# A change to a kernel

A Trainium2 kernel in raw Bass. Each change is traced through the code before it is run; then its result is given, and at the end why.

## The inputs

From the reference program:

~~~python
kernel_name = 'mk_early_fusion_embed_d2_tok_img768_r4_dc90ab'
~~~

The reference program's inputs, by name, type and shape:

~~~text
x: float32 [8, 3, 128, 128]
x_txt: int32 [8, 77]
mask_BS_i2_0: int32 [8, 77]
L0_tok_gamma: float32 [3840]
L0_tok_beta: float32 [3840]
L0_tok_W: float32 [3840, 192]
L0_tok_b: float32 [192]
L0_txt_token_table: float32 [8000, 192]
L0_txt_segm_table: float32 [3, 192]
L0_attn_W_qkv: float32 [192, 576]
L0_attn_W_proj: float32 [192, 192]
L0_attn_b_proj: float32 [192]
L0_attn_gamma: float32 [192]
L0_attn_beta: float32 [192]
L0_attn_random_features: float32 [64, 16]
L0_ffn_router_w: float32 [8, 192]
L0_ffn_w1: float32 [8, 512, 192]
L0_ffn_w2: float32 [8, 192, 512]
L1_attn_W_attn: float32 [192, 576]
L1_attn_W_proj: float32 [192, 192]
L1_ffn_gate_w: float32 [8, 192]
L1_ffn_w1: float32 [8, 512, 192]
L1_ffn_w2: float32 [8, 192, 512]
L1_ffn_w3: float32 [8, 512, 192]
L1_ffn_ws1: float32 [512, 192]
L1_ffn_ws2: float32 [192, 512]
L1_ffn_ws3: float32 [512, 192]
~~~

## The kernel

This version passes the check below. Parts that the changes do not touch are left out, as marked.

~~~python
from contextlib import ExitStack
import numpy as np
import concourse.bass as bass
from concourse import mybir
ALU = mybir.AluOpType
ACT = mybir.ActivationFunctionType
F32 = mybir.dt.float32
BF16 = mybir.dt.bfloat16
I32 = mybir.dt.int32
AX = mybir.AxisListType.X
B, SIDE, PATCH, CH = 8, 128, 16, 3
NP_ = (SIDE // PATCH) ** 2
VOCAB, NSEG = 8000, 3
NS = 77
C = 192
HC = C // 2
NH, DH, M = 12, 16, 64
NE, HID = 8, 512
# ... lines 19 to 27 left out
IT = B * NP_ // 128
NTOK = B * (NP_ + NS)
NT = -(-NTOK // 128)
ROWS = [min(128, NTOK - 128 * t) for t in range(NT)]
OFF = [128 * t for t in range(NT)]
# ... lines 33 to 35 left out
BOFF = [128 * t for t in range(IT)] + [IT * 128 + NS * b for b in range(B)]
CHUNK = [(0, 512, (0, 1, 2, 3)), (512, 512, (4, 5, 6, 7)), (1024, NTOK - 1024, (8,))]
TEXT_FIRST = [CHUNK[1], CHUNK[2], CHUNK[0]]
PAIR = 2 * (DH + 1)
NK = NP_ + NS
SPANS = [(0, [64 * b for b in range(B)], NP_), (512, [512 + NS * b for b in range(4)], NS),
         (512 + 4 * NS, [512 + NS * b for b in range(4, B)], NS)]
CHUNK1 = [(0, 512, 4), (512, 4 * NS, -(-(512 + 4 * NS) // 128)), (512 + 4 * NS, 4 * NS, NT)]
EPS = 1e-5
TOK = dict(x=(0, NJ * 512), x2=(4096, NJ * 512), w=(8192, NG * NJ * C), weff=(15872, NJ * (C + 1)), seg=(17416, TT * C),
           pos=(18376, TT * C), sums=(19336, 512 + 2 * C), part=(20232, 128))
A0 = dict(qT=(0, 2 * NTOK), kT=(2280, 2 * NTOK), sqk=(4560, 2 * NTOK), sqq=(24936, 2 * NTOK), kvn=(0, B * 6 * 32), kvd=(1536, B * 6 * 42), sel=(3552, 4 * C), qp=(4560, 6 * NTOK),
# ... lines 48 to 54 stand in the diff
MB = dict(xs=(0, 2 * (C + 1)), xsT=(386, 4 * 128), act=(898, 2 * HID), hT=(1922, 2 * HID), ys=(2946, 2 * C),
          back=(3330, 2 * NT * C), sh=(3330, 3 * HT * 512), sa=(9474, 2 * 512))
CAP = 128
NSLOT = (2 * NTOK + NE * (CAP - 1)) // CAP
# ... lines 59 to 62 left out
def build(nc, d, out):
    with ExitStack() as ctx:
        def sb(name, shape, dt=F32):
            return ctx.enter_context(nc.sbuf_tensor(name, shape, dt))
        def sem(name):
            return ctx.enter_context(nc.semaphore(name))
        arena = sb("arena", [128, ARENA])
        def at(place):
            return arena[:, place[0]:place[0] + place[1]]
        PS = ctx.enter_context(nc.psum_tensor("PS", [128, 8, 512], F32))
        H = sb("H", [128, NT, C])
        xnd = sb("xnd", [128, NT, C + 1])
        xn = xnd[:, :, 0:C]
        xnT = sb("xnT", [HC, 2, NTOK])
# ... lines 77 to 80 left out
        ident = sb("ident", [128, 128])
        identb = sb("identb", [128, 128], BF16)
# ... lines 83 to 86 left out
        mult = sb("mult", [KP, NJ])
# ... lines 88 to 91 left out
        bd = sb("bd", [HC, 2 * M])
        nbd = sb("nbd", [HC, 2 * M])
        wproj0 = sb("wproj0", [128, 2, C])
        rows3 = sb("rows3", [128, 3, C])
# ... lines 96 to 102 stand in the diff
        rt = sb("rt", [128, 6, NT, NE])
        rs = sb("rs", [128, 6, NT])
        run = sb("run", [128, 3, NE])
        cw = sb("cw", [128, 3, NT])
# ... lines 107 to 116 left out
        ld_tokc, ld_const, ld_ids, ld_a0, ld_moe, ld_a1 = (
            sem(n) for n in ("ld_tokc", "ld_const", "ld_ids", "ld_a0", "ld_moe", "ld_a1"))
        ld_x = [sem(f"ld_x{c}") for c in range(NCH)]
        ld_w = [sem(f"ld_w{c}") for c in range(NCH)]
        ld_e = [sem("ld_e0"), sem("ld_e1")]
        ld_sh, ld_blank, slots_zero = sem("ld_sh"), sem("ld_blank"), sem("slots_zero")
        gathered, idx_set = sem("gathered"), sem("idx_set")
        stored = sem("stored")
        ones_set, lg_set, v_ones0, v_ones1, kv_zero = (sem(n) for n in ("ones_set", "lg_set", "v_ones0", "v_ones1", "kv_zero"))
        x2_done, fold0, folded, strip_ps, strip_sb, tok_ps, sg_sb, tok_h, text_h = (
            sem(n) for n in ("x2_done", "fold0", "folded", "strip_ps", "strip_sb", "tok_ps", "sg_sb", "tok_h", "text_h"))
        mult_set, var_in, rs_out, mhalf_set = (sem(n) for n in ("mult_set", "var_in", "rs_out", "mhalf_set"))
        xn_ready = [sem(f"xn_ready{k}") for k in range(4)]
        tp_ps, tp_out = sem("tp_ps"), sem("tp_out")
        qk_ps, qk_sq, qk_out = (sem(n) for n in ("qk_ps", "qk_sq", "qk_out"))
        v_ps, v_out, ph_ps, ph_out, kv_ps, kv_top, kv_low = (sem(n) for n in ("v_ps", "v_out", "ph_ps", "ph_out", "kv_ps", "kv_top", "kv_low"))
        den_ps, den_sb, rden_set, bc_ps = (sem(n) for n in ("den_ps", "den_sb", "rden_set", "bc_ps"))
        o0_ps, den_out, att0, y0_ps, y0_out, xnb, yn, hb, h1 = (
            sem(n) for n in ("o0_ps", "den_out", "att0", "y0_ps", "y0_out", "xnb", "yn", "hb", "h1"))
        lg_ps = [sem(f"lg_ps{k}") for k in range(2)]
        rt_in = [sem(f"rt_in{k}") for k in range(2)]
        rt_exp = [sem(f"rt_exp{k}") for k in range(2)]
        masks_set = sem("masks_set")
        imp_in, imp_ps, imp_read = sem("imp_in"), sem("imp_ps"), sem("imp_read")
        rank_ps, sel_in, placed = ([sem(f"{n}{k}") for k in range(2)] for n in ("rank_ps", "sel_in", "placed"))
        u_ps, u_act, g_out = sem("u_ps"), sem("u_act"), sem("g_out")
        ysh_ps, ysh_acc = sem("ysh_ps"), sem("ysh_acc")
        sent_a, sent_b, sent, rows_set, dest_set = (
            [sem(f"{n}{k}") for k in range(2)] for n in ("sent_a", "sent_b", "sent", "rows_set", "dest_set"))
        xs_in = [[sem(f"xs_in{k}_{z}") for z in range(2)] for k in range(2)]
        ys_out = [[sem(f"ys_out{k}_{z}") for z in range(2)] for k in range(2)]
        xt_ps, xt_sb, up_ps, up_act, up_sb, ht_ps, ht_sb, dn_ps, dn_sb, added = (
            [sem(f"{n}{k}") for k in range(2)] for n in ("xt_ps", "xt_sb", "up_ps", "up_act", "up_sb", "ht_ps", "ht_sb",
# ... lines 150 to 157 stand in the diff
        wt = at(TOK["w"]).rearrange("p (c g j n) -> p c g j n", c=NCH, g=NG, j=JC)
        weff = at(TOK["weff"])[0:KP].rearrange("p (j n) -> p j n", j=NJ)
        seg = at(TOK["seg"]).rearrange("p (b n) -> p b n", b=TT)
        pos = at(TOK["pos"]).rearrange("p (b n) -> p b n", b=TT)
# ... lines 162 to 170 left out
        v0i = at(A0["vi"]).rearrange("p (t r b z e) -> p t r b z e", t=IT, r=6, b=2, z=2)
        v0i_flat = at(A0["vi"]).rearrange("p (t r n) -> p t r n", t=IT, r=6)
        kvn, kvd = (at(A0[n]).rearrange("p (b r c) -> p b r c", b=B, r=6) for n in ("kvn", "kvd"))
        sel = at(A0["sel"]).rearrange("p (q n) -> p q n", q=4)
        rden = at(A0["rden"]).rearrange("p (k n) -> p k n", k=2)
        qm = at(A1["q"])[0:HC].rearrange("p (z h n) -> p z h n", z=2, h=2)
# ... lines 177 to 183 stand in the diff
        cst = at(A1["cst"])
        own_img = cst[0:HC, 0:128]
# ... lines 186 to 192 stand in the diff
        xs = at(MB["xs"]).rearrange("p (z n) -> p z n", z=2)
        xsT = at(MB["xsT"])[0:HC].rearrange("p (z c n) -> p z c n", z=2, c=2)
        hact = at(MB["act"]).rearrange("p (z n) -> p z n", z=2)
        hT = at(MB["hT"]).rearrange("p (z i n) -> p z i n", z=2, i=HT)
# ... lines 197 to 205 left out
        NEED = [sum(BOFF[b] < OFF[t] + ROWS[t] for b in range(NB)) for t in range(NT)]
        UNITS = [(t, None, h) for t in range(IT) for h in range(2)] + [(None, b, h) for b in range(B) for h in range(2)]
        IMG_UNITS = 2 * IT
        AFTER_UNITS = len(UNITS)
        def parts_by(u):
# ... lines 211 to 223 stand in the diff
        PHI = [("k", t) for t in BTILES] + [("qt", 2 * h + u) for h in range(2) for u in range(2)] + [("qi", h) for h in range(2)]
        QTEXT = 8
        QK_BANK = [4 + n % 2 for n in range(QTEXT)] + list(range(4))
        QK = [(c, s, h) for c in TEXT_FIRST for s in range(2) for h in range(2)]
        TP_XN0, TP_XN1, TP_XN2, TP_ATT1, TP_XN3 = 0, NT, 2 * NT, 3 * NT, 3 * NT + NORMED
# ... lines 229 to 238 left out
        def _(sp):
            def load_expert(k, e, dst=None):
                w = arena[:, WBASE[k] + e * ES[k]:WBASE[k] + (e + 1) * ES[k]] if dst is None else dst[:]
                done = ld_e[k] if dst is None else ld_sh
                n = 2 * HID * (1 + k)
                sp.dma_start(w[0:HC, 0:n], d[f"m{k}_w1"][e]).then_inc(done, 16)
                sp.dma_start(w[:, n:], d[f"m{k}_w2"][e]).then_inc(done, 16)
# ... lines 246 to 285 left out
            for k in range(2):
                sp.dma_start(Xs[k].rearrange("(j p) c -> p j c", p=CAP),
                             blank[:].unsqueeze(1).broadcast_to([128, NSLOT, C + 1])).then_inc(slots_zero, 16)
# ... lines 289 to 302 left out
            sp.dma_start(cst, d["cst"]).then_inc(ld_a1, 16)
# ... lines 304 to 306 left out
            sp.wait_ge(y1_ps, NT)
# ... lines 308 to 310 left out
            for t in TILES:
                sp.wait_ge(added[1], 2 * (t - t % 3) + 3 + t % 3 + 1)
                sp.dma_start(out[OFF[t]:OFF[t] + ROWS[t], :], H[0:ROWS[t], t, :]).then_inc(stored, 16)
            sp.wait_ge(stored, 16 * NT)
        @block.gpsimd
        def _(pool):
            steps = [0]
            def step(ins):
                steps[0] += 1
                ins.then_inc(pool_step, 1)
                pool.wait_ge(pool_step, steps[0])
# ... lines 322 to 327 left out
            def rsqrt_tiles(tiles):
                rsqrt(ROWS[tiles[0]], slice(tiles[0], tiles[0] + len(tiles)))
# ... lines 330 to 355 left out
            for n, t in enumerate(TILES_TF):
                P = ROWS[t]
                pool.wait_ge(tp_ps, TP_XN0 + n + 1)
                pool.tensor_tensor(out=xn[0:P, t, :], in0=xn[0:P, t, :], in1=rows3[0:P, 0, :], op=ALU.add).then_inc(xnb, 1)
                pool.tensor_tensor(out=H[0:P, t, :], in0=H[0:P, t, :], in1=rows3[0:P, 2, :], op=ALU.add).then_inc(hb, 1)
# ... lines 361 to 364 left out
            def dispatch(k):
                pool.wait_ge(slots_zero, 32)
                for c, tiles, done in ((0, TILES[:SENT_A], sent_a), (0, TILES[SENT_A:], sent_b), (1, TILES[:SENT_A], sent),
# ... lines 368 to 370 left out
                    for t in tiles:
                        pool.indirect_dma_start(out=Xs[k], out_offset=bass.IndirectOffsetOnAxis(ap=place[0:ROWS[t], c, t:t + 1], axis=0),
                                                in_=xnd[0:ROWS[t], t, :], in_offset=None).then_inc(done[k], 16)
# ... lines 374 to 392 left out
            for tiles in LATE:
                rsqrt_tiles(tiles)
            dispatch(0)
            pool.memset(at((A1["vi"][0], A1["vi"][1] + A1["vz"][1])), 0.0).then_inc(v_ones1, 1)
            pool.memset(negm, 0.0).then_inc(v_ones1, 1)
            slots(0)
            for _, _, tiles in CHUNK:
                rsqrt_tiles(tiles)
# ... lines 401 to 408 stand in the diff
            slots(1)
        @block.scalar
        def _(act):
            A = nc.scalar.activation
            def tp_evac(n, t, dst, bank=None):
                off, P = t if isinstance(t, tuple) else (OFF[t], ROWS[t])
                act.wait_ge(tp_ps, n + 1)
                A(dst[:, :, off:off + P], PS[0:HC, 6 + n % 2 if bank is None else bank, 0:256].rearrange("p (h n) -> p h n", h=2)[:, :, 0:P],
                  ACT.Copy).then_inc(tp_out, 1)
            act.wait_ge(ld_tokc, 48)
            A(weff[:, :, C:C + 1], mult[:].unsqueeze(2), ACT.Copy).then_inc(mult_set, 1)
            for c in range(NCH):
                js = slice(JC * c, JC * c + JC)
                act.wait_ge(ld_x[c], 16)
                A(x2[:, js, :], xT[:, js, :], ACT.Square).then_inc(x2_done, 1)
                act.wait_ge(ld_w[c], 16)
                for jj in range(JC):
                    j = JC * c + jj
                    A(weff[:, j, 0:C], wt[:, c, 0, jj, :], ACT.Copy, scale=gb[:, 0, 0, j:j + 1]).then_inc(fold0, 1)
            act.wait_ge(strip_ps, 1)
            A(x2sum, PS[:, 5, :], ACT.Copy).then_inc(strip_sb, 1)
            act.wait_ge(strip_ps, 2)
            A(wsum.rearrange("p (u n) -> p u n", u=2), PS[:, 6:8, 0:C], ACT.Copy).then_inc(strip_sb, 1)
            act.wait_ge(tok_ps, 2)
            A(sgbw[:], PS[:, 4, 0:2 * C], ACT.Copy).then_inc(sg_sb, 1)
            for n, t in enumerate(TILES_TF[:TT]):
                tp_evac(TP_XN0 + n, t, xnT)
            def squared(n):
                (off, N, _), s, h = QK[n]
                if n < QTEXT:
                    act.wait_ge(qk_ps, n + 1)
                    src = PS[0:HC, QK_BANK[n], 0:N]
                    A(qkT[s][:, h, off:off + N], src, ACT.Copy).then_inc(qk_out, 1)
# ... lines 442 to 444 left out
                A(sq[s][:, h, off:off + N], src, ACT.Square).then_inc(qk_sq, 1)
            def values(n):
                t = BTILES[n]
                act.wait_ge(v_ps, n + 1)
                if t >= IT:
                    A(v0[0:NS, t - IT, :, 0:DH], PS[0:NS, 6 + n % 2, 0:C].rearrange("p (h e) -> p h e", h=NH),
                      ACT.Copy).then_inc(v_out, 1)
                else:
                    for bb in range(2):
                        rows = slice(64 * bb, 64 * bb + 64)
                        A(v0i[rows, t, :, bb, :, 0:DH], PS[rows, 6 + n % 2, 0:C].rearrange("p (r z e) -> p r z e", r=6, z=2),
                          ACT.Copy).then_inc(v_out, 1)
            def features(n):
# ... lines 458 to 460 left out
                if kind == "k":
                    P = BROWS[r]
                    A(kp[0:P, r, :].rearrange("p (h i n) -> p i h n", h=2, i=3),
                      PS[0:P, b0:b0 + 3, 0:4 * M].rearrange("p i (h n) -> p i h n", h=2), ACT.Exp).then_inc(ph_out, 1)
                elif kind == "qt":
                    h, off = r // 2, 512 + 4 * NS * (r % 2)
                    A(qp[:, 3 * h:3 * h + 3, off:off + 4 * NS], PS[:, b0:b0 + 3, 0:4 * NS], ACT.Exp).then_inc(ph_out, 1)
                else:
                    A(qp[:, 3 * r:3 * r + 3, 0:512], PS[:, b0:b0 + 3, :], ACT.Exp).then_inc(ph_out, 1)
# ... lines 470 to 485 left out
            for t in range(IT):
# ... lines 487 to 489 left out
                A(kvn[rows, 2 * t:2 * t + 2, :, DH:2 * DH].rearrange("p b r c -> p r b c"), num, ACT.Copy).then_inc(kv_low, 1)
                A(kvd[rows, 2 * t:2 * t + 2, :, 11:12].rearrange("p b r c -> p r b c"), ksum, ACT.Copy).then_inc(kv_low, 1)
            act.wait_ge(den_ps, 1)
            A(rden[:, 0, :], PS[:, 6, 0:2 * NK], ACT.Copy, bias=float(M) * 1e-6).then_inc(den_sb, 1)
            for s, (_, places, w) in enumerate(SPANS):
                N = len(places) * w
                act.wait_ge(bc_ps, s + 1)
                A(den[:, s, 0, 0:N], PS[:, BC_BANK[s], 0:N], ACT.Copy).then_inc(den_out, 1)
                A(den[0:64, s, 1, 0:N], PS[64:128, 3 + s, 0:N], ACT.Copy).then_inc(den_out, 1)
            def turned_rows(k, j, z):
# ... lines 500 to 502 left out
                A(xsT[:, z, :, :], PS[0:HC, 6, 0:256].rearrange("p (c n) -> p c n", c=2), ACT.Copy).then_inc(xt_sb[k], 1)
            def activate(k, j, z):
# ... lines 505 to 508 left out
                A(hact[:, z, :], PS[:, bank, :], ACT.Silu).then_inc(up_act[k], 1)
            def result(k, j, z, round_):
# ... lines 511 to 513 left out
                A(ys[:, z, :], PS[:, 7, 0:C], ACT.Copy).then_inc(dn_sb[k], 1)
# ... lines 515 to 540 left out
            def route_exp(k):
                act.wait_ge(rt_in[k], 1)
                A(rt[:, 0], rt[:, 0], ACT.Exp).then_inc(rt_exp[k], 1)
            for t in TILES:
                tp_evac(TP_XN1 + t, t, xnT)
            route_exp(0)
            slots(0)
            done = 0
            for c, (off, N, need) in enumerate(CHUNK1):
                for t in TILES[done:need]:
                    tp_evac(TP_XN2 + t, t, xnT)
                done = need
                for h in range(2):
                    act.wait_ge(q1_ps, 4 * c + h + 1)
                    for z in range(2):
                        A(qm[:, z, h, off:off + N], PS[0:HC, h, 0:N], ACT.Copy, scale=qmask[:, z:z + 1]).then_inc(q1_act, 1)
            act.wait_ge(v_ones1, 2)
            for n in range(2 * B):
                act.wait_ge(v1_ps, n + 1)
                b, src = n % B, PS[:, 4 + n % 2, 0:C]
                if n < B:
                    for z in range(2):
                        rows = slice(64 * z, 64 * z + 64)
                        A(vi[rows, b, :, DH * z:DH * z + DH], src[rows, 0:HC].rearrange("p (r e) -> p r e", e=DH),
                          ACT.Copy).then_inc(v1_out, 1)
                else:
                    A(vz[0:NS, b].rearrange("p r (z e) -> p z r e", z=2)[:, :, :, 0:DH],
                      src[0:NS].rearrange("p (z r e) -> p z r e", z=2, e=DH), ACT.Copy).then_inc(v1_out, 1)
            def turned_max(u):
                P = 128 if u < IMG_UNITS else NS
# ... lines 571 to 592 stand in the diff
                N = CHUNK[n // HT][1]
                act.wait_ge(u_ps, n + 1)
                if n >= 2:
                    act.wait_ge(g_out, n - 1)
                A(sa[:, n % 2, 0:N], PS[:, 2 * (n % 2), 0:N], ACT.Silu).then_inc(u_act, 1)
            shared(0)
            for t in TILES[NORMED:]:
                tp_evac(TP_XN3 + t - NORMED, t, xnT)
# ... lines 601 to 605 left out
        def _(dve):
            V = nc.vector
            steps, norms = [0], [0]
            def step(ins):
                steps[0] += 1
                ins.then_inc(dve_step, 1)
                dve.wait_ge(dve_step, steps[0])
            def tile_stats(tiles, src, ready):
                P = ROWS[tiles[0]]
# ... lines 615 to 622 left out
            def ln_power(tiles):
                P, t0, n = ROWS[tiles[0]], tiles[0], len(tiles)
                dve.wait_ge(dve_step, steps[0])
                V.tensor_scalar(rstd[0:P, 0, t0:t0 + n], mv[0:P, t0:t0 + n, 1], EPS, None, ALU.add).then_inc(var_in, 1)
# ... lines 627 to 629 left out
            def tile_scale(tiles, src, done):
                P = ROWS[tiles[0]]
                for t in tiles:
                    V.tensor_scalar(xn[0:P, t, :], src[0:P, t, :], mv[0:P, t, 0:1], rstd[0:P, 1, t:t + 1],
                                    ALU.subtract, ALU.mult).then_inc(done, 1)
# ... lines 635 to 653 left out
            for c in range(NCH):
                dve.wait_ge(ld_w[c], 16)
                for g in range(1, NG):
                    for jj in range(JC):
# ... lines 658 to 662 left out
                        V.scalar_tensor_tensor(out=weff[:, j, 0:C], in0=wt[:, c, g, jj, :], scalar=gb[:, 0, g, j:j + 1],
                                               in1=weff[:, j, 0:C], op0=ALU.mult, op1=ALU.add).then_inc(folded, 1)
            dve.wait_ge(ld_const, 32)
            dve.wait_ge(gathered, 32 * TT)
            for P, b in ((128, slice(0, TT - 1)), (ROWS[-1], slice(TT - 1, TT))):
                step(V.tensor_tensor(out=seg[0:P, b], in0=seg[0:P, b], in1=pos[0:P, b], op=ALU.add))
                t = slice(IT + b.start, IT + b.stop)
                V.tensor_tensor(out=H[0:P, t, :], in0=H[0:P, t, :], in1=seg[0:P, b], op=ALU.add).then_inc(text_h, 1)
            layernorm(CHUNK[1:], H, lambda t: dve.wait_ge(text_h, 2), xn_ready[0])
# ... lines 672 to 676 left out
            V.tensor_scalar(rstd[:, 0, 0:IT], tst[:, 2, :], EPS, None, ALU.add).then_inc(var_in, 1)
# ... lines 678 to 682 left out
            for t in range(IT):
                step(V.scalar_tensor_tensor(out=H[:, t, :], in0=PS[:, t, 0:C], scalar=rstd[:, 1, t:t + 1],
                                            in1=sgbw[:, C:2 * C], op0=ALU.mult, op1=ALU.add))
                V.scalar_tensor_tensor(out=H[:, t, :], in0=sgbw[:, 0:C], scalar=tst[:, 4, t:t + 1],
                                       in1=H[:, t, :], op0=ALU.mult, op1=ALU.add).then_inc(tok_h, 1)
            layernorm(CHUNK[:1], H, lambda t: dve.wait_ge(tok_h, t + 1), xn_ready[0])
# ... lines 689 to 708 left out
            def projected0(t):
                P = ROWS[t]
                dve.wait_ge(y0_ps, t + 1)
                V.tensor_tensor(out=xn[0:P, t, :], in0=PS[0:P, 3 * (t % 2), 0:C], in1=xn[0:P, t, :], op=ALU.add).then_inc(y0_out, 1)
# ... lines 713 to 717 left out
            def affine(tiles):
# ... lines 719 to 721 left out
                for t in tiles:
                    dve.wait_ge(yn, t + 1)
                    V.scalar_tensor_tensor(out=H[0:P, t, :], in0=xn[0:P, t, :], scalar=rstd[0:P, 1, t:t + 1], in1=H[0:P, t, :],
                                           op0=ALU.mult, op1=ALU.add).then_inc(h1, 1)
# ... lines 726 to 776 left out
            def route_pick(k):
# ... lines 778 to 787 left out
                V.tensor_tensor(out=rt[:, 4], in0=rt[:, 2], in1=rt[:, 3], op=ALU.add).then_inc(sel_in[k], 1)
# ... lines 789 to 791 left out
            def route_place(k):
# ... lines 793 to 796 left out
                c0 = NE * NT + NE
# ... lines 798 to 818 left out
            def second_rows(k, half):
                ts = (slice(0, SENT_A), slice(SENT_A, NT))[half]
                dve.wait_ge((sent_a, sent_b)[half][k], 16 * (ts.stop - ts.start))
                V.tensor_scalar(xnd[:, ts, C], token[:, ts], float(CHOICE), None, ALU.add).then_inc(rows_set[k], 1)
            def route_weights(k):
                if k == 0:
                    dve.wait_ge(imp_ps, 1)
                    V.tensor_reduce(out=run[:, 0, :], in_=PS[:, 5, 0:NT * NE].rearrange("p (t e) -> p e t", t=NT),
                                    axis=AX, op=ALU.add).then_inc(imp_read, 1)
# ... lines 828 to 866 left out
            def combine(k, tiles):
                for c in range(2):
                    for n, t in enumerate(tiles):
# ... lines 870 to 874 left out
                        V.scalar_tensor_tensor(out=H[0:P, t, :], in0=yback[0:P, c, t, :], scalar=cw[0:P, c, t:t + 1],
                                               in1=H[0:P, t, :], op0=ALU.mult, op1=ALU.add).then_inc(added[k], 1)
# ... lines 877 to 892 left out
            layernorm(CHUNK, H, combine_and_wait, xn_ready[2])
            dve.wait_ge(ld_a1, 64)
            for c, (off, N, _) in enumerate(CHUNK1):
                for h in range(2):
                    dve.wait_ge(q1_ps, 4 * c + 2 + h + 1)
                    bs, ks = (slice(0, B), slice(0, NP_)) if c == 0 else (slice(4 * c - 4, 4 * c), slice(NP_, NK))
                    dst = kT1[:, h, :].rearrange("p (b n) -> p b n", b=B)[:, bs, ks]
                    V.tensor_copy(dst, PS[0:HC, 2 + h, 0:N].rearrange("p (b n) -> p b n", n=ks.stop - ks.start)).then_inc(q1_dve, 1)
            def row_max(u):
                P, w = (128, NP_) if u < IMG_UNITS else (NS, NK)
                dve.wait_ge(s_ps, u + 1)
                if u >= 2:
                    dve.wait_ge(nt_ps, u - 1)
                V.tensor_reduce(out=negm[0:P, u % 2, :].rearrange("p (i n) -> p i n", i=3)[:, :, 0:2],
                                in_=PS[0:P, 0:3, 0:2 * w].rearrange("p i (z n) -> p i z n", z=2), axis=AX, op=ALU.max,
                                negate=True).then_inc(mx_set, 1)
            def divide(u):
                t, b, h = UNITS[u]
                dve.wait_ge(o1_ps, u + 1)
                off, N = (BOFF[t], 128) if t is not None else (BOFF[IT + b], NS)
                if u >= 2:
                    dve.wait_ge(att1, u - 1)
                step(V.reciprocal(rec[:, u % 2, 0:N], PS[0:HC, 6 + u % 2, 128:128 + N]))
                V.tensor_tensor(out=attT1[:, h, off:off + N], in0=PS[0:HC, 6 + u % 2, 0:N], in1=rec[:, u % 2, 0:N],
                                op=ALU.mult).then_inc(att1, 1)
            def h3_in(t):
                dve.wait_ge(h3, t + 1)
# ... lines 920 to 929 stand in the diff
                    ln_power(POWER_AT[u])
                if u in SCALE_AT:
                    if SCALE_AT[u] in [tiles[0] for tiles in POWER_AT.values()]:
# ... lines 933 to 943 stand in the diff
                for n in range(HT * s + first, HT * s + first + count):
                    dve.wait_ge(u_act, n + 1)
                    V.tensor_tensor(out=shT[:, s, n % HT, 0:N], in0=sa[:, n % 2, 0:N], in1=PS[:, 2 * (n % 2) + 1, 0:N],
                                    op=ALU.mult).then_inc(g_out, 1)
            def add_shared(s):
                for t in CHUNK[s][2]:
                    P = ROWS[t]
                    dve.wait_ge(ysh_ps, t + 1)
                    V.tensor_tensor(out=H[0:P, t, :], in0=PS[0:P, 4 + t % 2, 0:C], in1=H[0:P, t, :], op=ALU.add).then_inc(ysh_acc, 1)
# ... lines 953 to 971 left out
        def _(pe):
            mm = nc.tensor.matmul
            def turn(n, t, src, rows=None, bank=None):
                if bank is not None:
                    pass
                elif n >= 2:
                    pe.wait_ge(tp_out, n - 1)
                P = rows or ROWS[t]
                for h in range(2):
                    last = nc.tensor.transpose(PS[0:HC, 6 + n % 2 if bank is None else bank, 128 * h:128 * h + P], src[0:P, t, h * HC:(h + 1) * HC],
                                               ident[0:P, 0:P])
                last.then_inc(tp_ps, 1)
# ... lines 984 to 1023 left out
            def query_key(n):
                (off, N, _), s, h = QK[n]
                pe.wait_ge(tp_out, TP_XN0 + (4, 5, 9)[n // 4])
# ... lines 1027 to 1084 left out
            for t in range(IT):
# ... lines 1086 to 1090 left out
                for r in range(6):
                    f, c0 = r * 128, 2 * PAIR * r
# ... lines 1093 to 1095 left out
                    for bb in range(2):
                        b, c1 = 2 * t + bb, c0 + PAIR * bb
# ... lines 1098 to 1151 left out
            def logits(k, base, turned):
                def route(t):
                    pe.wait_ge(tp_out, base + t - turned + 1)
# ... lines 1155 to 1168 left out
            def summed(bank, col, rows, src, last_sem):
# ... lines 1170 to 1172 left out
                if last_sem is not None:
# ... lines 1174 to 1251 left out
            n, done = 0, 0
            for ci, (off, N, need) in enumerate(CHUNK1):
                for t in TILES[done:need]:
                    pe.wait_ge(xn_ready[2], t + 1)
                    turn(TP_XN2 + t, t, xn)
                done = need
                pe.wait_ge(tp_out, TP_XN2 + need)
                for s in range(2):
                    for h in range(2):
                        if ci >= 1:
                            if s == 0:
                                pe.wait_ge(q1_act, 2 * (ci - 1) + h + 1)
                            else:
                                pe.wait_ge(q1_dve, 2 * (ci - 1) + h + 1)
                        for c in range(2):
                            last = mm(PS[0:HC, n % 4, 0:N], wat[:, c, s * C + h * HC:s * C + (h + 1) * HC], xnT[:, c, off:off + N],
# ... lines 1268 to 1270 left out
            for n in range(2 * B):
# ... lines 1272 to 1277 left out
                for p0, off, w, c0, N in parts:
                    for c in range(2):
                        last = mm(bank[p0:p0 + w, 0:N], xnT[:, c, off:off + w], wat[:, c, 2 * C + c0:2 * C + c0 + N],
                                  start=(c == 0), stop=(c == 1))
# ... lines 1282 to 1295 stand in the diff
                            if t is not None:
                                p0, P, qoff, koff = 64 * k, NP_, BOFF[t] + 64 * k, NK * (2 * t + k)
                            else:
                                p0, P, qoff, koff = 0, NS, BOFF[IT + b], NK * b
                            last = mm(PS[p0:p0 + P, i, w * z:w * z + w], three(qm, i)[:, z, h, qoff:qoff + P],
                                      three(kT1, i)[:, h, koff:koff + w], start=False, stop=True, skip_group_check=True)
                last.then_inc(s_ps, 1)
# ... lines 1303 to 1311 stand in the diff
                    pe.wait_ge(s_exp, parts_by(u - 1))
                pe.wait_ge(nt_sb, u + 1)
                P = 128 if t is not None else NS
# ... lines 1315 to 1323 stand in the diff
                                qoff, koff = BOFF[t] + 64 * k, NK * (2 * t + k)
                                last = mm(PS[64 * z:64 * z + 64, 3 + i, 64 * k:64 * k + 64], three(kT1, i)[:, h, koff:koff + NP_],
                                          three(qm, i)[:, z, h, qoff:qoff + NP_], start=False, stop=True, skip_group_check=True)
                else:
                    qoff, koff = BOFF[IT + b], NK * b
                    for z in range(2):
                        for i in range(3):
                            mm(PS[0:NS, 3 + i, NS + NS * z:2 * NS + NS * z], three(own_txt, i)[:, z, :], three(negT, i)[:, u % 2, 0:NS],
# ... lines 1332 to 1401 stand in the diff
                off, N, _ = CHUNK[s]
                for n in range(HT * s + first, HT * s + first + count):
                    if n >= 2:
                        pe.wait_ge(g_out, n - 1)
                    for q in range(2):
                        for c in range(2):
                            last = mm(PS[:, 2 * (n % 2) + q, 0:N], wsh1[q][:, c, (n % HT) * 128:(n % HT) * 128 + 128],
                                      xnT[:, c, off:off + N], start=(c == 0), stop=(c == 1))
                    last.then_inc(u_ps, 1)
            def out_shared(s):
                pe.wait_ge(g_out, HT * s + HT)
                for t in CHUNK[s][2]:
                    P, o = ROWS[t], OFF[t] - CHUNK[s][0]
# ... lines 1415 to 1420 left out
            pe.wait_ge(tp_out, TP_XN3)
            hidden_shared(0, 0, 1)
            pe.wait_ge(h3, NT)
# ... lines 1424 to 1435 left out
def arrange(x, x_txt, mask_BS_i2_0, L0_tok_gamma, L0_tok_beta, L0_tok_W, L0_tok_b, L0_txt_token_table, L0_txt_segm_table,
# ... lines 1437 to 1466 left out
    pos = np.where(np.arange(C) % 2 == 0, np.sin(ang), np.cos(ang)).astype(f)
# ... lines 1468 to 1472 left out
    a["ids"] = np.concatenate([in_tiles(v.reshape(-1)) for v in (x_txt, mask_BS_i2_0)], 1)
# ... lines 1474 to 1492 left out
    a["rows3"] = np.stack([np.broadcast_to(v, (128, C)) for v in (L0_attn_b_proj, L0_attn_gamma, L0_attn_beta)], 1)
    a["rw"] = np.stack([halves(L0_ffn_router_w.T), halves(L1_ffn_gate_w.T)], 1)
    a["rank"] = np.broadcast_to(np.arange(NE, 0, -1).astype(f), (128, NE))
    wv = np.asarray(L1_attn_W_attn)[:, 2 * C:].reshape(C, NH // 2, 2, DH).transpose(0, 2, 1, 3).reshape(C, C)
    a["wat"] = halves(np.concatenate([np.asarray(L1_attn_W_attn)[:, :2 * C], wv], 1))
    a["wproj1"] = halves(L1_attn_W_proj)
# ... lines 1499 to 1506 stand in the diff
    one_img = np.where(row[:, None] // NP_ == np.arange(32)[None, :] // DH, 1.0, 0.0)
    one_txt = np.broadcast_to(np.arange(32)[None, None, :] // DH == np.arange(2)[None, :, None], (128, 2, 32)).reshape(128, 64)
    a["cst"] = np.concatenate([own_img, own_txt, one_img, one_txt, ci, ct, cit, ctt], 1).astype(f)
    def up(w):
        return halves(w.T).reshape(HC, 2 * HID)
    def down(w):
        return np.asarray(w).T.reshape(HT, 128, C).transpose(1, 0, 2).reshape(128, HT * C)
    a["m0_w1"] = np.stack([up(L0_ffn_w1[e]) for e in range(NE)])
    a["m0_w2"] = np.stack([down(L0_ffn_w2[e]) for e in range(NE)])
# ... lines 1516 to 1518 left out
    a["m1_w1"] = np.stack([np.concatenate([up(g1[e]), up(g3[e])], 1) for e in range(NE + 1)])
    a["m1_w2"] = np.stack([down(w) for w in g2])
    row = [(np.arange(NE * NT) % NT != 0), np.ones(NE), np.tile(CAP * np.arange(MAXT), NE), np.arange(NSLOT)]
    row = np.broadcast_to(np.concatenate(row).astype(f), (128, NE * NT + NE + NE * MAXT + NSLOT))
    token = 128 + np.arange(128, dtype=f)[:, None] + 128 * np.arange(NT, dtype=f)[None, :]
    a["blank"] = np.concatenate([np.zeros((128, C), f), np.arange(128, dtype=f)[:, None]], 1)
    a["routec"] = np.concatenate([row, token, np.triu(np.ones((128, 128), f), 1)], 1)
    return a
def kernel(**inputs):
# ... lines 1528 to 1541 left out
    return np.concatenate([got[:B * NP_].reshape(B, NP_, C), got[B * NP_:].reshape(B, NS, C)], 1)
~~~

## The check

Each version is built for the chip and then run in the instruction-level simulator with its race detector on. The run must end, and the outputs must be finite and agree with the reference within bounds. A version can fail by a data race, a semaphore race, a deadlock, NaN or inf, wrong values, a read of memory that it has not written, or a refusal by the build. The simulator fills memory that was never written with NaN and refuses most reads of bytes that still belong to an earlier tile.

## Change 1, to the kernel above

~~~diff
--- before.py
+++ after.py
@@ -48,7 +48,7 @@
           kp=(11328, NB * NH * M), attTa=(11328, NTOK), den=(12456, 3 * 2 * 512), rden=(15528, 2 * 2 * NK), v=(20544, B * NH * 17),
           vi=(22176, IT * 6 * 2 * PAIR), attTb=(23808, NTOK))
 A1 = dict(q=(0, 4 * NTOK), kT=(4512, 2 * NTOK), vi=(6800, B * 6 * 32), vz=(8336, B * 6 * 96), attT=(12944, 2 * NTOK),
-          pT=(15200, 2 * 9 * NS), negm=(16586, 2 * HC), negT=(16778, 2 * 128), rec=(17034, 2 * 128), cst=(17290, 128 + 2 * NS + 32 + 64 + 2 * NK))
+          pT=(15200, 3 * 9 * NS), negm=(17279, 2 * HC), negT=(17471, 2 * 128), rec=(17727, 2 * 128), cst=(17983, 128 + 2 * NS + 32 + 64 + 2 * NK))
 ES = (2 * HID + HT * C, 4 * HID + HT * C)
 ARENA = A0["attTb"][0] + A0["attTb"][1] + 6 * ES[0]
 WBASE = (ARENA - NE * ES[0], ARENA - NE * ES[1])
@@ -96,7 +96,7 @@
         wat = sb("wat", [HC, 2, 3 * C])
         wproj1 = sb("wproj1", [HC, 2, C])
         qmask = sb("qmask", [HC, 2])
-        cmask = sb("cmask", [128, 2 * NK], BF16)
+        cmask = sb("cmask", [128, NK], BF16)
         rw = sb("rw", [HC, 2, 2, NE])
         rank = sb("rank", [128, NE])
         lg = sb("lg", [128, NT, NE])
@@ -150,8 +150,8 @@
                                                          "dn_ps", "dn_sb", "added"))
         back = [sem(f"back{t}") for t in range(NT)]
         q1_ps, q1_act, q1_dve, v1_ps, v1_out = (sem(n) for n in ("q1_ps", "q1_act", "q1_dve", "v1_ps", "v1_out"))
-        s_ps, mx_set, nt_ps, nt_sb, st_ps, s_exp, o1_ps, att1, y1_ps, h3 = (
-            sem(n) for n in ("s_ps", "mx_set", "nt_ps", "nt_sb", "st_ps", "s_exp", "o1_ps", "att1", "y1_ps", "h3"))
+        s_ps, mx_set, nt_ps, nt_sb, st_ps, s_exp, p_mask, o1_ps, att1, y1_ps, h3 = (
+            sem(n) for n in ("s_ps", "mx_set", "nt_ps", "nt_sb", "st_ps", "s_exp", "p_mask", "o1_ps", "att1", "y1_ps", "h3"))
         dve_step, pool_step = sem("dve_step"), sem("pool_step")
         xT = at(TOK["x"])[0:KP].rearrange("p (j n) -> p j n", j=NJ)
         x2 = at(TOK["x2"])[0:KP].rearrange("p (j n) -> p j n", j=NJ)
@@ -177,7 +177,7 @@
         kT1 = at(A1["kT"])[0:HC].rearrange("p (h n) -> p h n", h=2)
         vi = at(A1["vi"]).rearrange("p (b r e) -> p b r e", b=B, r=NH // 2)
         vz = at(A1["vz"]).rearrange("p (b r e) -> p b r e", b=B, r=NH // 2)
-        pT = at(A1["pT"]).rearrange("p (u n) -> p u n", u=2)
+        pT = at(A1["pT"]).rearrange("p (u n) -> p u n", u=3)
         negm = at(A1["negm"]).rearrange("p (u n) -> p u n", u=2)
         negT = at(A1["negT"])[0:HC].rearrange("p (u n) -> p u n", u=2)
         rec = at(A1["rec"])[0:HC].rearrange("p (u n) -> p u n", u=2)
@@ -186,7 +186,9 @@
         own_txt = cst[0:HC, 128:128 + 2 * NS].rearrange("p (z n) -> p z n", z=2)
         one_img = cst[:, 128 + 2 * NS:160 + 2 * NS]
         one_txt = cst[0:NS, 160 + 2 * NS:224 + 2 * NS].rearrange("p (z n) -> p z n", z=2)
-        cmaskf = cst[:, 224 + 2 * NS:]
+        cmaskf = cst[:, 224 + 2 * NS:224 + 2 * NS + NK]
+        keep_img = cst[:, 224 + 2 * NS + NK:224 + 2 * NS + NK + NP_]
+        keep_txt = cst[0:NS, 224 + 2 * NS + NK + NP_:]
         attT1 = at(A1["attT"])[0:HC].rearrange("p (h n) -> p h n", h=2)
         tri = routec[:, NE * NT + NE + NE * MAXT + NSLOT + NT:]
         token = routec[:, NE * NT + NE + NE * MAXT + NSLOT:NE * NT + NE + NE * MAXT + NSLOT + NT]
@@ -211,13 +213,13 @@
             return min(u + 1, IMG_UNITS) + 2 * max(0, u + 1 - IMG_UNITS)
         def done_by(t):
             return 2 * NEED[t]
-        PROJECT_AT = {4: 0, 6: 1, 8: 2, 10: 3, 14: 4, 18: 5, 20: 6, 24: 7, 25: 8}
+        PROJECT_AT = {5: 0, 7: 1, 9: 2, 11: 3, 15: 4, 19: 5, 21: 6, 25: 7, 26: 8}
         STEPS = max(PROJECT_AT) + 1
-        STATS_AT = {5: 0, 7: 1, 9: 2, 11: 3, 15: 4, 19: 5}
-        POWER_AT = {11: [0, 1, 2, 3], 19: [4, 5]}
-        SCALE_AT = {12: 0, 13: 1, 15: 2, 16: 3, 21: 4, 22: 5}
+        STATS_AT = {6: 0, 8: 1, 10: 2, 12: 3, 16: 4, 20: 5}
+        POWER_AT = {12: [0, 1, 2, 3], 20: [4, 5]}
+        SCALE_AT = {13: 0, 14: 1, 16: 2, 17: 3, 22: 4, 23: 5}
         NORMED = 6
-        TURN_AT = {15: 0, 16: 1, 17: 2, 19: 3, 22: 4, 23: 5}
+        TURN_AT = {16: 0, 17: 1, 18: 2, 20: 3, 23: 4, 24: 5}
         LATE = [[6, 7], [8]]
         TURNS = [TURN_AT[u] for u in sorted(TURN_AT)]
         BTILES = list(range(IT, NB)) + list(range(IT))
@@ -401,8 +403,16 @@
             pool.wait_ge(ld_a1, 64)
             pool.tensor_copy(identb[:], ident[:]).then_inc(masks_set, 1)
             pool.tensor_copy(cmask[:], cmaskf[:]).then_inc(masks_set, 1)
-            for u in sorted(POWER_AT):
-                rsqrt_tiles(POWER_AT[u])
+            for u in range(AFTER_UNITS):
+                if u in POWER_AT:
+                    rsqrt_tiles(POWER_AT[u])
+                pool.wait_ge(s_exp, parts_by(u))
+                if u < IMG_UNITS:
+                    p, keep = pT[:, u % 3, 0:384].rearrange("p (x n) -> p x n", x=6), keep_img.unsqueeze(1).broadcast_to([128, 6, NP_])
+                else:
+                    p = pT[0:NS, u % 3, 3 * NS:9 * NS].rearrange("p (x n) -> p x n", x=6)
+                    keep = keep_txt.unsqueeze(1).broadcast_to([NS, 6, NS])
+                pool.tensor_tensor(out=p, in0=p, in1=keep, op=ALU.min).then_inc(p_mask, 1)
             for tiles in LATE:
                 rsqrt_tiles(tiles)
             dispatch(1)
@@ -571,22 +581,22 @@
                 act.wait_ge(nt_ps, u + 1)
                 if u >= 2:
                     act.wait_ge(st_ps, u - 1)
-                A(negT[:, u % 2, 0:P], PS[0:HC, 6 + u % 2, 256:256 + P], ACT.Copy).then_inc(nt_sb, 1)
+                A(negT[:, u % 2, 0:P], PS[0:HC, 6 + (u + 1) % 2, 256:256 + P], ACT.Copy).then_inc(nt_sb, 1)
             def probs(u):
                 act.wait_ge(st_ps, u + 1)
-                if u >= 2:
-                    act.wait_ge(o1_ps, u - 1)
+                if u >= 3:
+                    act.wait_ge(o1_ps, u - 2)
                 if u < IMG_UNITS:
-                    A(pT[:, u % 2, 0:384].rearrange("p (i n) -> p i n", i=3), PS[:, 3:6, 0:128], ACT.Exp).then_inc(s_exp, 1)
+                    A(pT[:, u % 3, 0:384].rearrange("p (i n) -> p i n", i=3), PS[:, 3:6, 0:128], ACT.Exp).then_inc(s_exp, 1)
                 else:
-                    A(pT[:, u % 2, 0:3 * NS].rearrange("p (i n) -> p i n", i=3), PS[:, 3:6, 0:NS], ACT.Exp).then_inc(s_exp, 1)
-                    A(pT[0:NS, u % 2, 3 * NS:9 * NS].rearrange("p (i n) -> p i n", i=3), PS[0:NS, 3:6, NS:3 * NS],
+                    A(pT[:, u % 3, 0:3 * NS].rearrange("p (i n) -> p i n", i=3), PS[:, 3:6, 0:NS], ACT.Exp).then_inc(s_exp, 1)
+                    A(pT[0:NS, u % 3, 3 * NS:9 * NS].rearrange("p (i n) -> p i n", i=3), PS[0:NS, 3:6, NS:3 * NS],
                       ACT.Exp).then_inc(s_exp, 1)
             for u in range(STEPS):
                 if u < AFTER_UNITS:
                     turned_max(u)
                 if u in TURN_AT:
-                    tp_evac(TP_ATT1 + TURNS.index(TURN_AT[u]), TURN_AT[u], xnT, 6 + u % 2)
+                    tp_evac(TP_ATT1 + TURNS.index(TURN_AT[u]), TURN_AT[u], xnT, 6 + (u + 1) % 2)
                 if u < AFTER_UNITS:
                     probs(u)
             def shared(n):
@@ -920,10 +930,15 @@
             dve.wait_ge(v_ones1, 2)
             row_max(0)
             for u in range(STEPS):
+                if 2 <= u < AFTER_UNITS + 2:
+                    divide(u - 2)
                 if u + 1 < AFTER_UNITS:
                     row_max(u + 1)
-                if 1 <= u < AFTER_UNITS + 1:
-                    divide(u - 1)
+                if u in PROJECT_AT:
+                    t = PROJECT_AT[u]
+                    P = ROWS[t]
+                    dve.wait_ge(y1_ps, t + 1)
+                    V.tensor_tensor(out=H[0:P, t, :], in0=PS[0:P, 6 + (u + 1) % 2, 0:C], in1=H[0:P, t, :], op=ALU.add).then_inc(h3, 1)
                 if u in STATS_AT:
                     tile_stats([STATS_AT[u]], H, h3_in)
                 if u in POWER_AT:
@@ -933,11 +948,6 @@
                         norms[0] += 1
                         dve.wait_ge(rs_out, norms[0])
                     tile_scale([SCALE_AT[u]], H, xn_ready[3])
-                if u in PROJECT_AT:
-                    t = PROJECT_AT[u]
-                    P = ROWS[t]
-                    dve.wait_ge(y1_ps, t + 1)
-                    V.tensor_tensor(out=H[0:P, t, :], in0=PS[0:P, 6 + u % 2, 0:C], in1=H[0:P, t, :], op=ALU.add).then_inc(h3, 1)
             layernorm([(0, 0, tiles) for tiles in LATE], H, h3_in, xn_ready[3])
             def gate_shared(s, first=0, count=HT):
                 N = CHUNK[s][1]
@@ -1282,14 +1292,16 @@
                 last.then_inc(v1_ps, 1)
             def three(x, i):
                 return x[32 * i:32 * i + 32]
-            def scores(u):
-                t, b, h = UNITS[u]
+            def causal(u):
                 if u >= 1:
                     pe.wait_ge(mx_set, u)
-                P, c0, w, m0, n = (128, 0, NP_, 0, NP_) if t is not None else (NS, NP_, NK, NP_, NS)
+                P, c0, w, m0, n = (128, 0, NP_, 0, NP_) if u < IMG_UNITS else (NS, NP_, NK, NP_, NS)
                 for i in range(3):
                     mm(PS[0:P, i, 0:2 * w].rearrange("p (z n) -> p z n", z=2)[:, :, c0:], identb[0:P, 0:P],
                        cmask[0:P, m0:m0 + n].unsqueeze(1).broadcast_to([P, 2, n]), start=True, stop=False, skip_group_check=True)
+            def scores(u):
+                t, b, h = UNITS[u]
+                w = NP_ if t is not None else NK
                 for z in range(2):
                     for k in range(2 if t is not None else 1):
                         for i in range(3):
@@ -1303,9 +1315,9 @@
             def turn_max(u):
                 P = 128 if u < IMG_UNITS else NS
                 pe.wait_ge(mx_set, u + 1)
-                if u >= 2:
-                    pe.wait_ge(att1, u - 1)
-                nc.tensor.transpose(PS[0:HC, 6 + u % 2, 256:256 + P], negm[0:P, u % 2, :], ident[0:P, 0:P]).then_inc(nt_ps, 1)
+                if u >= 3:
+                    pe.wait_ge(att1, u - 2)
+                nc.tensor.transpose(PS[0:HC, 6 + (u + 1) % 2, 256:256 + P], negm[0:P, u % 2, :], ident[0:P, 0:P]).then_inc(nt_ps, 1)
             def scores_turned(u):
                 t, b, h = UNITS[u]
                 if u >= 1:
@@ -1315,9 +1327,6 @@
                 for i in range(3):
                     mm(PS[:, 3 + i, 0:P], three(own_img, i), three(negT, i)[:, u % 2, 0:P], start=True, stop=False, skip_group_check=True)
                 if t is not None:
-                    for i in range(3):
-                        mm(PS[:, 3 + i, 0:128].rearrange("p (k n) -> p k n", k=2), identb[:],
-                           cmask[:, NK:NK + NP_].unsqueeze(1).broadcast_to([128, 2, NP_]), start=False, stop=False, skip_group_check=True)
                     for k in range(2):
                         for z in range(2):
                             for i in range(3):
@@ -1332,70 +1341,70 @@
                                start=False, stop=False, skip_group_check=True)
                     for z in range(2):
                         for i in range(3):
-                            mm(PS[64 * z:64 * z + 64, 3 + i, 0:NS], three(kT1, i)[:, h, koff:koff + NP_],
+                            mm(PS[0:NS, 3 + i, NS + NS * z:2 * NS + NS * z], three(kT1, i)[:, h, koff + NP_:koff + NK],
                                three(qm, i)[:, z, h, qoff:qoff + NS], start=False, stop=True, skip_group_check=True)
-                    for i in range(3):
-                        mm(PS[0:NS, 3 + i, NS:3 * NS].rearrange("p (z n) -> p z n", z=2), identb[0:NS, 0:NS],
-                           cmask[0:NS, NK + NP_:2 * NK].unsqueeze(1).broadcast_to([NS, 2, NS]), start=False, stop=False,
-                           skip_group_check=True)
                     for z in range(2):
                         for i in range(3):
-                            last = mm(PS[0:NS, 3 + i, NS + NS * z:2 * NS + NS * z], three(kT1, i)[:, h, koff + NP_:koff + NK],
+                            last = mm(PS[64 * z:64 * z + 64, 3 + i, 0:NS], three(kT1, i)[:, h, koff:koff + NP_],
                                       three(qm, i)[:, z, h, qoff:qoff + NS], start=False, stop=True, skip_group_check=True)
                 last.then_inc(st_ps, 1)
             def weigh(u):
                 t, b, h = UNITS[u]
-                pe.wait_ge(s_exp, parts_by(u))
-                if u in PROJECT_AT:
-                    pe.wait_ge(h3, PROJECT_AT[u] + 1)
-                if u in TURN_AT:
-                    pe.wait_ge(tp_out, TP_ATT1 + TURNS.index(TURN_AT[u]) + 1)
+                pe.wait_ge(p_mask, u + 1)
+                if u + 1 in PROJECT_AT:
+                    pe.wait_ge(h3, PROJECT_AT[u + 1] + 1)
+                if u + 1 in TURN_AT:
+                    pe.wait_ge(tp_out, TP_ATT1 + TURNS.index(TURN_AT[u + 1]) + 1)
                 for c0, ones_ in ((0, False), (128, True)):
                     if t is not None:
                         for k in range(2):
                             for i in range(3):
                                 last = mm(PS[32 * i:32 * i + 32, 6 + u % 2, c0 + 64 * k:c0 + 64 * k + 64],
                                           one_img if ones_ else vi[:, 2 * t + k, 3 * h + i, :],
-                                          pT[:, u % 2, 128 * i + 64 * k:128 * i + 64 * k + 64], start=True, stop=True)
+                                          pT[:, u % 3, 128 * i + 64 * k:128 * i + 64 * k + 64], start=True, stop=True)
                     else:
                         o = PS[:, 6 + u % 2, c0:c0 + NS]
                         for i in range(3):
-                            mm(o[32 * i:32 * i + 32], one_img if ones_ else vi[:, b, 3 * h + i, :], pT[:, u % 2, NS * i:NS * i + NS],
+                            mm(o[32 * i:32 * i + 32], one_img if ones_ else vi[:, b, 3 * h + i, :], pT[:, u % 3, NS * i:NS * i + NS],
                                start=True, stop=False)
                         for z in range(2):
                             for i in range(3):
                                 c1 = 3 * NS + 2 * NS * i + NS * z
                                 last = mm(o[32 * i:32 * i + 32], one_txt[:, z, :] if ones_ else vz[0:NS, b, 3 * h + i, 32 * z:32 * z + 32],
-                                          pT[0:NS, u % 2, c1:c1 + NS], start=False, stop=(z == 1))
+                                          pT[0:NS, u % 3, c1:c1 + NS], start=False, stop=(z == 1))
                 last.then_inc(o1_ps, 1)
             pe.wait_ge(masks_set, 2)
             pe.wait_ge(q1_act, 12)
             pe.wait_ge(q1_dve, 6)
             pe.wait_ge(v1_out, 3 * B)
             pe.wait_ge(tp_out, TP_XN2 + NT)
+            causal(0)
             scores(0)
             for u in range(STEPS):
                 if u < AFTER_UNITS:
                     turn_max(u)
                 if u + 1 < AFTER_UNITS:
-                    scores(u + 1)
-                if 1 <= u < AFTER_UNITS + 1:
-                    weigh(u - 1)
+                    causal(u + 1)
+                if 2 <= u < AFTER_UNITS + 2:
+                    weigh(u - 2)
                 if u in TURN_AT or u in PROJECT_AT:
-                    pe.wait_ge(att1, min(u - 1, AFTER_UNITS))
+                    if u >= 3:
+                        pe.wait_ge(att1, min(u - 2, AFTER_UNITS))
                     if u < AFTER_UNITS:
                         pe.wait_ge(nt_sb, u + 1)
                 if u in TURN_AT:
                     b = TURN_AT[u]
                     pe.wait_ge(xn_ready[3], b + 1)
-                    turn(TP_ATT1 + TURNS.index(b), b, xn, ROWS[b], 6 + u % 2)
+                    turn(TP_ATT1 + TURNS.index(b), b, xn, ROWS[b], 6 + (u + 1) % 2)
                 if u in PROJECT_AT:
                     t = PROJECT_AT[u]
                     P = ROWS[t]
                     pe.wait_ge(att1, done_by(t))
                     for c in range(2):
-                        last = mm(PS[0:P, 6 + u % 2, 0:C], attT1[:, c, OFF[t]:OFF[t] + P], wproj1[:, c, :], start=(c == 0), stop=(c == 1))
+                        last = mm(PS[0:P, 6 + (u + 1) % 2, 0:C], attT1[:, c, OFF[t]:OFF[t] + P], wproj1[:, c, :], start=(c == 0), stop=(c == 1))
                     last.then_inc(y1_ps, 1)
+                if u + 1 < AFTER_UNITS:
+                    scores(u + 1)
                 if u < AFTER_UNITS:
                     scores_turned(u)
             def hidden_shared(s, first=0, count=HT):
@@ -1499,8 +1508,8 @@
     a["qmask"] = (0.25 * (np.arange(HC)[:, None] // DH % 2 == np.arange(2)[None, :])).astype(f)
     ci = np.where(np.arange(64)[None, :] <= (np.arange(128) % 64)[:, None], 0.0, -1e9)
     ct = np.where(np.arange(NS)[None, :] <= np.arange(128)[:, None], 0.0, -1e9)
-    cit = np.where(np.arange(64)[None, :] >= (np.arange(128) % 64)[:, None], 0.0, -1e9)
-    ctt = np.where(np.arange(NS)[None, :] >= np.arange(128)[:, None], 0.0, -1e9)
+    cit = np.where(np.arange(64)[None, :] >= (np.arange(128) % 64)[:, None], 2.0, 0.0)
+    ctt = np.where(np.arange(NS)[None, :] >= np.arange(128)[:, None], 2.0, 0.0)
     row = np.arange(128)
     own_img = np.where(row[:, None] % 32 == np.arange(128)[None, :] // NP_, 1.0, 0.0)
     own_txt = np.where(row[:, None] % 32 == np.arange(2 * NS)[None, :] // NS, 1.0, 0.0)
~~~

### Trace

1. Hunks in order.
 - A1: `pT` grows to three slots of 9*NS; `negm`, `negT`, `rec`, `cst` move up.
 - `cmask` shrinks to [128, NK]. Semaphore `p_mask` is new. `pT` view has u=3.
 - `cst` tail is split into `cmaskf`, `keep_img`, `keep_txt`.
 - PROJECT/STATS/POWER/SCALE/TURN tables shift by one (tile 8 goes to 26).
 - Pool: per-unit loop with rsqrt and an in-place `ALU.min` on `pT`.
 - ACT: negT and turn evacuation move to bank 6+(u+1)%2; probs uses slot u%3.
 - DVE: divide(u-2) first, then row_max(u+1), then the projection add.
 - PE: `causal` split from `scores`, mask matmuls dropped from scores_turned, weigh two units late.
 - arrange: cit and ctt hold 2.0/0.0.

2. Layout. NS=77, NK=141, NTOK=1128. `pT` is 2079 words, 15200 to 17279; negm ends 17471, negT 17727, rec 17983. cst is 128+154+32+64+282=660, ending at 18643. ES is (1792, 2816), ARENA is 24936+10752=35688, WBASE[1]=13160. Expert 1 of layer 1 covers 15976 to 18792 and expert 2 starts at 18792. Does cst newly touch a weight block? Its end moves from 17950 to 18643, still inside expert 1, which the old layout also overlapped. `sp.wait_ge(y1_ps, NT)` is printed; the loads around it are left out, but no new block is entered. The older tenant there, `kp` (11328 to 20544), covered the old and the new ranges alike.

3. Constants. The concatenation is 128, 154, 32, 64, then ci 64, ct 77, cit 64, ctt 77. `cmaskf` is columns 378 to 519, `keep_img` 519 to 583, `keep_txt` 583 to 660 on 77 rows. `causal` reads `cmask[0:P, m0:m0+n]` with (0,64) or (64,77), inside 141. Pool reads cst after `pool.wait_ge(ld_a1, 64)`. All bytes have a writer.

4. Mask meaning. On image units `pT` rows are 64z+key and columns 128i+64k+query; six groups of 64 match `keep_img[key, query]`, 2.0 where query >= key. On text, columns 231 to 693 are six groups of 77 on 77 rows. Allowed entries are exp(s-max), about 1 at most, so min with 2.0 keeps them. Forbidden ones become 0 even if the exponential is large, since min(large, 0)=0. The row maximum still comes from the -1e9 masked scores. The text-to-image-key part needs no mask. The values agree.

5. Pool operand legality: fp32 SBUF in and out, 128 or 77 partitions, broadcast second input, no PSUM. Each partition reads only its own data, so the Q7-core caution about cross-partition reads does not apply. `pool.wait_ge(s_exp, parts_by(u))` covers u+1 for images and both text exps (unit 8: 10). PE's `pe.wait_ge(p_mask, u + 1)` therefore also covers the unmasked text part, transitively.

6. `pT` reuse. probs(u) overwrites slot u%3, last read by weigh(u-3). `act.wait_ge(o1_ps, u - 2)` needs weighs 0..u-3. For u=3: o1_ps>=1, weigh(0), issued at PE step 2. PE step 2 waits p_mask 1, from ACT step 0. No cycle.

7. Banks 0 to 2. causal(u+1) waits mx_set u+1, so row_max(u) has finished. It starts each bank once over all its rows; scores(u+1) comes later on the same queue with start=False. Between them PE writes only banks 6 and 7, so the has_written bits survive. On text, the unstarted columns 0 to 63 of each z have cleared bits and are overwritten, as the Trainium skill's PSUM page states for a clear bit.

8. Banks 3 to 5. own_img starts all 128 rows. On text, columns 77 to 231 are first written by own_txt with cleared bits, then kT1 adds; the reordered last matmul carries `st_ps`. Row group i always writes bank 3+i, so different row tiles do not meet in a bank. The wait on `parts_by(u - 1)` keeps PE off a bank ACT reads.

9. Banks 6 and 7. At step u, bank u%2 takes weigh(u-2); bank (u+1)%2 takes turn_max(u) and TURN/PROJECT(u).
 - Does turn_max(u) overwrite what divide(u-3) reads? `att1 >= u - 2` covers divides 0..u-3. At u=3: divide(0), bank 0; turn_max(3) goes to bank 0. For u=2, bank 1 held only turn_max(0), and scores_turned(0) waited nt_sb.
 - weigh(u-2) enters the bank of turn_max(u-1), freed by nt_sb u in scores_turned(u-1), and of TURN/PROJECT(u-1). With v=u-2, `if u + 1 in PROJECT_AT` tests v+1=u-1: h3 or tp_out is awaited. Tile turn at 16: weigh(15), step 17, waits.
 - TURN/PROJECT(u) waits att1 u-2 and nt_sb u+1, so divide(u-3) and ACT's copy are over.
 - ACT's copy of turn_max(u+1) and divide(u-2) share bank u%2, but turn_max(u+1) waited att1 u-1.
 - Tail: step 25 project in bank 6 waits att1 23 (divide(22)); step 26 in bank 7 waits 24, and TURN(24) was awaited by weigh(23). Later users follow `pe.wait_ge(h3, NT)`; hidden_shared(0,0,1) uses banks 0 and 1, already read.

10. Projection counts. NEED is 1,2,3,4,6,8,9,11,12, so done_by is 2,4,6,8,12,16,18,22,24. Weighs issued by step u are u-1: at 5,7,9,11,15,19,21 they are 4,6,8,10,14,18,20; at 25 and 26, 24. All suffice.

11. Deadlock. PE step u may wait on att1 before scores(u+1), while DVE's row_max(u+1) waits for scores(u+1). Could DVE be stuck before the needed divide? divide(u-2) precedes row_max(u+1) in DVE step u, and its weigh is already issued. The projection add follows, and h3 is needed only at PE step u+1. Closes.
 Pool at u=12 blocks in rsqrt until DVE's ln_power at step 12; DVE by then needs weigh(10) (p_mask 11, done) and scores(13). Mask 12 is first needed at PE step 14. SCALE at 13 waits rs_out, which needs only pool's rsqrt at 12. At u=20 the same: DVE step 20 needs weigh(18), and weigh(20) is at step 22.
 TURN 16,17,18,20,23,24 against SCALE 13,14,16,17,22,23: each earlier. STATS 6,8,10,12,16,20 each follow PROJECT by one; power at 12 and 20 comes after the stats of that step.

12. Loop ends: AFTER_UNITS=24, STEPS=27. weigh and divide run for u=2..25, units 0 to 23. Pool runs 24 masks, p_mask ends at 24, matching weigh(23). LATE order on pool and DVE is kept.

13. Forecast: no fault found. The riskiest new access is weigh(u-2) writing the bank that held TURN/PROJECT(u-1); the shifted `u + 1 in PROJECT_AT` and `TURN_AT` waits close it. The in-place min is closed by `p_mask` and by the three-slot `o1_ps` wait. The left-out load lines remain the main uncertainty.

Verdict before the run: it passes the check (chance of passing: 88 in 100).

### Result

The version was refused by the build.

~~~text
AssertionError: tensor_tensor on nc.gpsimd: min with in0 dt.float32, in1 dt.float32 and out dt.float32 has no Pool-engine datapath: with a floating-point out the Pool engine runs only pow, or add, subtract and mult on floating-point inputs (neuron-cc: NCC_IBIR766 "the Pool engine only supports pow/add/subtract/mult for float TensorTensor", or NCC_IXCG966 / NCC_IXCG083 when in0 is a 32- or 64-bit integer); use nc.vector.tensor_tensor
  line 1548, in kernel: build(nc, aps, out)
  line 317, in build: @block.gpsimd
  line 415, in _: pool.tensor_tensor(out=p, in0=p, in1=keep, op=ALU.min).then_inc(p_mask, 1)
~~~

## Trying a fix

The build refuses the call `pool.tensor_tensor(out=p, in0=p, in1=keep, op=ALU.min)`: with a floating-point output the Pool engine runs only pow, or add, subtract and mult on floating-point inputs, and `p` and `keep` are float32. Step 5 checked the space, partitions and dtypes of the operands but not the operation. The line is new in this change, as are the 2.0 and 0.0 of `cit` and `ctt` that suit a minimum. A repair that keeps the masking on Pool can zero the forbidden probabilities and leave the allowed ones alone with an operation Pool has. Multiplication by 1.0 or 0.0 does so, and it needs both constant tables changed, since 2.0 would scale the image keys and the text keys. Moving the minimum to the Vector engine would put a new wait on `s_exp` into its ordered loop and give up the work split of the change. No other printed Pool instruction uses a minimum.

~~~diff
--- before.py
+++ after.py
@@ -413,5 +413,5 @@
                     p = pT[0:NS, u % 3, 3 * NS:9 * NS].rearrange("p (x n) -> p x n", x=6)
                     keep = keep_txt.unsqueeze(1).broadcast_to([NS, 6, NS])
-                pool.tensor_tensor(out=p, in0=p, in1=keep, op=ALU.min).then_inc(p_mask, 1)
+                pool.tensor_tensor(out=p, in0=p, in1=keep, op=ALU.mult).then_inc(p_mask, 1)
             for tiles in LATE:
                 rsqrt_tiles(tiles)
@@ -1509,6 +1509,6 @@
     ci = np.where(np.arange(64)[None, :] <= (np.arange(128) % 64)[:, None], 0.0, -1e9)
     ct = np.where(np.arange(NS)[None, :] <= np.arange(128)[:, None], 0.0, -1e9)
-    cit = np.where(np.arange(64)[None, :] >= (np.arange(128) % 64)[:, None], 2.0, 0.0)
-    ctt = np.where(np.arange(NS)[None, :] >= np.arange(128)[:, None], 2.0, 0.0)
+    cit = np.where(np.arange(64)[None, :] >= (np.arange(128) % 64)[:, None], 1.0, 0.0)
+    ctt = np.where(np.arange(NS)[None, :] >= np.arange(128)[:, None], 1.0, 0.0)
     row = np.arange(128)
     own_img = np.where(row[:, None] % 32 == np.arange(128)[None, :] // NP_, 1.0, 0.0)
~~~

Float32 multiplication is among the operations the message allows, and the semaphores and operand shapes stay as they were. Allowed entries keep their bits and forbidden finite entries become 0. The new risk is overflow: a forbidden score more than about 88 above the allowed maximum gives infinity, and infinity times 0 is NaN, which the minimum avoided. Scores of normalized rows scaled by 0.25 likely stay far below that. A fault that the refusal hid may still show. Chance of passing: 83 in 100.

The patched version passed the check.

The run confirms that the build accepts the float32 product on Pool and that the simulated outputs agree with the reference on the check's inputs; the patched version was not run on a chip. The try says that the product needs both constant tables changed; only `ctt` needed it. On an image unit a factor of 2.0 would reach every allowed entry of `pT`, so the sum with `vi` and the sum with `one_img` would both double and `divide` would cancel it. On a text unit the image keys are not masked, so 2.0 on the text keys alone would change the weights. The patch cures the fault for the check and keeps the masking of `pT` on Pool, while `causal` still masks the scores for the row maximum on the PE. It gives up the minimum's answer for an infinite exponential, which no run tested alone. `nc.vector.tensor_tensor` is another place to mend.

## Why change 1 failed

The build judges a Pool `tensor_tensor` by its operation together with its dtypes; the rule comes from the message, and operands that are legal in memory and shape do not satisfy it. Before the change no Pool instruction masked the probabilities: `scores_turned` added the -1e9 entries of `cmask` by matmul ahead of the exponential, and the printed Pool `tensor_tensor` calls were float additions.

On a chip. The build refuses this version, so no program exists and nothing reaches a chip.

The trace in hindsight. Step 5 went wrong. It opened "Pool operand legality: fp32 SBUF in and out" and checked dtype, memory, partition count and broadcast, but never the pair of operation and dtype.

The printed code gave the whole combination: `op=ALU.min`, the float32 default of `sb`, and the `@block.gpsimd` block. The printed Pool `tensor_tensor` calls in the passing kernel all use `ALU.add`, so no printed line showed min building on that engine. The refusal rule itself appears in the message, so knowing the builder's rule was needed.

Step 4's reading of the min as a correct mask holds as arithmetic but was not run; the patched version ran a product with 1.0 or 0.0 instead, which gives the same result for finite exponentials. The recounted layout, bank parities, `done_by` values and step numbers in steps 2, 9, 10 and 11 agree with the code. The trace named no fault at all, so step 13's "no fault found" and the verdict fell with step 5; the main uncertainty was the new Pool operation, not the left-out load lines.

To carry over. When elementwise work is placed on the Pool engine, check the operation together with its dtypes, not only the operands' memory and shape. Here float32 `tensor_tensor` with min is refused, while the kernel's own `ALU.add` calls build.
